# A change to a kernel

A Trainium2 kernel in Tile for eight cores. Each change is traced through the code before it is run; then its result is given, and at the end why.

## The inputs

From the reference program:

~~~python
kernel_name = 'mk_xattn_seq_d2_seqx_r2_433d2f'
~~~

The reference program's inputs, by name, type and shape, before any split over the cores:

~~~text
x: bfloat16 [4, 1024, 512]
ctx_1024: bfloat16 [4, 1024, 512]
L0_xattn_Wq1: bfloat16 [16, 512, 32]
L0_xattn_Wk1: bfloat16 [16, 512, 32]
L0_xattn_Wv1: bfloat16 [16, 512, 32]
L0_xattn_Wq2: bfloat16 [16, 512, 32]
L0_xattn_Wk2: bfloat16 [16, 512, 32]
L0_xattn_Wv2: bfloat16 [16, 512, 32]
L0_xattn_ln1_g: bfloat16 [512]
L0_xattn_ln1_b: bfloat16 [512]
L0_xattn_ln2_g: bfloat16 [512]
L0_xattn_ln2_b: bfloat16 [512]
L0_xattn_ln3_g: bfloat16 [512]
L0_xattn_ln3_b: bfloat16 [512]
L0_xattn_fc1_w: bfloat16 [512, 512]
L0_xattn_fc1_b: bfloat16 [512]
L0_xattn_fc2_w: bfloat16 [512, 512]
L0_xattn_fc2_b: bfloat16 [512]
~~~

## The kernel

This version passes the check below. Parts that the changes do not touch are left out, as marked.

~~~python
import numpy as np
import ml_dtypes
import concourse.bass as bass
import concourse.tile as tile
from concourse import mybir
from concourse.masks import make_identity
from concourse.libnrt import PhysicalAddress, get_dma_mask_from_physical, logical_to_physical_core_id
from concourse.kernels.custom_comms.operand import DstId, remote_transfer
BF = mybir.dt.bfloat16
F32 = mybir.dt.float32
ALU = mybir.AluOpType
ACTF = mybir.ActivationFunctionType
AX = mybir.AxisListType
H, D, DK, S, B = 16, 512, 32, 1024, 4
EPS = 1e-5
NPT = 17
PVLAG = 8
GROUPS = [list(range(8))]
SCALE = 1.0 / np.sqrt(32.0)
SAFE_LO, SAFE_HI = 1e-25, 1e30
def input_shard_spec():
    four = (("core_a", "core_b"), None, None)
    return {"x": four, "ctx_1024": four}
def _consts():
    p = np.arange(128)
    a = p % 64
    i = np.arange(64)
    diag = np.zeros((2, 128, 2, 64), np.float32)
    tidx = np.zeros((2, 128, 8), np.float32)
    tq = np.zeros((2, 128, 2, 4), np.float32)
    tkey = np.zeros((3, S), np.float32)
    for c in range(2):
        off = np.where(p < 64, c, 1 - c)
        tidx[c] = 128 * np.arange(8)[None, :] + 2 * a[:, None] + off[:, None]
        for qs in range(2):
            qoff = c if qs == 0 else 1 - c
            diag[c, :, qs] = (2 * a + off)[:, None] <= (2 * i + qoff)[None, :]
            tq[c, :, qs] = 256 * np.arange(4)[None, :] + 2 * p[:, None] + qoff
        tkey[c] = tidx[c].T.reshape(-1)
    tidx2 = np.zeros((128, 8), np.float32)
    for cp in range(2):
        for m in range(4):
            tidx2[:, cp * 4 + m] = 256 * m + 2 * p + cp
    tkey[2] = tidx2.T.reshape(-1)
    return diag.astype(ml_dtypes.bfloat16), tidx, tidx2, tkey, tq
def kernel(tc, ins, outs):
    nc = tc.nc
    x, ctx = ins["x"], ins["ctx_1024"]
    W = {k: ins["L0_xattn_" + k] for k in (
# ... lines 50 to 53 left out
    par = nc.snap(pid % 2)
# ... lines 55 to 57 left out
    diag_d = nc.inline_tensor(diag_np, name="diagc")
# ... lines 59 to 63 left out
    PE, ACT, DVE, POOL = (mybir.EngineType.PE, mybir.EngineType.Activation,
                          mybir.EngineType.DVE, mybir.EngineType.Pool)
    with ExitStack() as es:
        cp = es.enter_context(tc.tile_pool(name="const", bufs=1))
        big = es.enter_context(tc.tile_pool(name="big", bufs=1))
        stg = es.enter_context(tc.tile_pool(name="stg", bufs=3))
        ptp = es.enter_context(tc.tile_pool(name="pt", bufs=NPT))
        wk = es.enter_context(tc.tile_pool(name="wk", bufs=2))
        sm = es.enter_context(tc.tile_pool(name="sm", bufs=3))
        psp = es.enter_context(tc.tile_pool(name="ps", bufs=1, space=bass.MemoryType.PSUM))
        es.enter_context(tc.manual_schedule(engines={PE, ACT, DVE, POOL}))
        def bank(b, shape, dtype=F32):
            two = int(np.prod(shape[1:])) * (2 if dtype == BF else 4) > 2048
            return psp.tile(shape, dtype, name="bk%d%s" % (b, "w" if two else ""), offset=2048 * b)
        def pair_exchange(moves):
            dsts = [d for d, _ in moves]
            with tc.collective(replica_groups=GROUPS, shared_outs=dsts, sems=2) as cc:
                passed = cc.remote_sem_update_broadcast(cc.sems[1]).ins
                n = 0
                for arm in tc.SwitchCoreId([POOL], n=128):
                    to = logical_to_physical_core_id(arm.logical ^ 1, arm.node_id_4, trn_type="TRN2")
                    mask = get_dma_mask_from_physical(arm.pa.phys, to)
                    pa = PhysicalAddress.from_phys(to)
                    n = len(moves) * bin(mask).count("1")
                    for d, s in moves:
                        cc.remote_dma_fused([remote_transfer(
                            dst_ids=[DstId(rid=pa.rid, pnc=pa.pnc)], dma_engine_mask=mask,
                            remote_sem=cc.sems[0].sem, src=s, dst=d)])
                cc.wait_inc(cc.sems[0], n, acquire=dsts)
                cc.wait_inc(cc.sems[1], passed.remote_sem_inc(), acquire=dsts)
        x_sb = big.tile([128, 8, D], BF, name="x_sb", tag="A")
# ... lines 95 to 98 left out
        def load_half(name, eng, pool, dst=None, which=None):
            t = pool.tile([128, 8, 4, DK], BF, name="wst" if pool is stg else "w_" + name) if dst is None else dst
            wv = W[name].rearrange("(c h) (p j) k -> c p h (j k)", c=2, p=128)
            eng.dma_start(out=t[:].rearrange("p h j k -> p h (j k)") if dst is None else t,
                          in_=wv[bass.ds(par if which is None else which, 1)].squeeze(0))
            return t
        def relayout(dst, src, eng=None):
            (eng or nc.vector).tensor_copy(dst.rearrange("p j (h k) -> p h j k", k=DK), src)
        wk1n = load_half("Wk1", nc.sync, stg)
        wq1n = load_half("Wq1", nc.scalar, stg)
        wv1 = load_half("Wv1", nc.sync, big)
        x0T = cp.tile([128, 4], BF, name="x0T")
        nc.scalar.dma_start(out=x0T[:], in_=x[0, 0].rearrange("(p j) -> p j", p=128))
        diag = cp.tile([128, 2, 64], BF, name="diag")
        nc.scalar.dma_start(out=diag[:], in_=diag_d[bass.ds(par, 1)].squeeze(0))
        tidx = cp.tile([128, 8], F32, name="tidx")
        nc.scalar.dma_start(out=tidx[:], in_=tidx_d[bass.ds(par, 1)].squeeze(0))
        ctx_sb = big.tile([128, 2, 4, D], BF, name="ctx_sb")
        cv = ctx[0].rearrange("(m p two) d -> two p m d", p=128, two=2)
        for c in range(2):
            nc.sync.dma_start(out=ctx_sb[:, c], in_=cv[c])
        xo = big.tile([128, 4, D], BF, name="xo")
        xov = x[0].rearrange("(m p two) d -> two p m d", p=128, two=2)
        wk2n = load_half("Wk2", nc.sync, stg)
        wv2 = load_half("Wv2", nc.sync, big)
        nc.sync.dma_start(out=xo[:], in_=xov[bass.ds(par, 1)].squeeze(0))
        wq2n = stg.tile([128, 16, 4, DK], BF, name="wst")
# ... lines 126 to 128 left out
        for nme in ("fc1_w", "fc2_w"):
            t = stg.tile([128, 4, D], BF, name="wst")
            nc.sync.dma_start(out=t[:], in_=W[nme].rearrange("(c p) i -> p c i", p=128))
            fcn.append(t)
        tidx2 = cp.tile([128, 8], F32, name="tidx2")
        nc.sync.dma_start(out=tidx2[:], in_=tidx2_d[:, :])
        cols = cp.tile([128, 5, 4], BF, name="cols")
# ... lines 136 to 138 left out
        bc = {}
        for nme in ("ln1_g", "ln1_b", "ln2_g", "ln2_b", "fc2_b", "ln3_g", "ln3_b"):
            t = cp.tile([128, D], BF, name="bc_" + nme)
            nc.sync.dma_start(out=t[:], in_=W[nme][:].partition_broadcast(128))
            bc[nme] = t
        ident = cp.tile([128, 128], BF, name="ident")
        make_identity(nc, ident[:])
        ones = cp.tile([128, 128], BF, name="ones")
        nc.vector.memset(ones[:], 1.0)
        mhalf = cp.tile([128, 1], F32, name="mhalf")
        nc.vector.memset(mhalf[:], -0.5)
        colf = cp.tile([128, 5, 4], F32, name="colf")
        def vcopy(o, i):
            nc.vector.tensor_copy(o, i)
        def acopy(o, i):
            nc.scalar.copy(o, i)
        K1T = big.tile([128, 2, S], BF, name="K1T")
        Q1T = big.tile([128, 2, 2, 512], BF, name="Q1T")
        V1 = big.tile([128, 8, 8, 33], BF, name="V1")
        xT = big.tile([128, 4, S], BF, name="xT", tag="E")
        wk1 = big.tile([128, 4, 256], BF, name="wk1")
        wq1 = big.tile([128, 4, 256], BF, name="wq1")
        wk2 = big.tile([128, 4, 256], BF, name="wk2")
        wq2 = big.tile([128, 4, 512], BF, name="wq2")
        ctxT = big.tile([128, 4, S], BF, name="ctxT")
        V2 = [big.tile([128, 8, 8, 33], BF, name="V2_%d" % i) for i in range(2)]
        lens = cp.tile([128, 2, H], F32, name="lens")
        dnx = [0]
        def dn(shape, dtype=F32):
            dnx[0] ^= 1
            return bank(6 + dnx[0], shape, dtype)
        def qcols(k, qs):
            return xT[:, k, :].rearrange("p (j two i) -> p j two i", two=2, i=64)[:, :, qs, :]
        def projT(dst, w, chunk, rhs_of_k, cpy, b=None):
            ps = dn([128, 512]) if b is None else bank(b, [128, 512])
            for k in range(4):
                nc.tensor.matmul(ps[:], w[:, k, 128 * chunk:128 * chunk + 128], rhs_of_k(k),
                                 start=(k == 0), stop=(k == 3))
            cpy(dst, ps[:])
        def k1_half(chunk, half, cpy=vcopy, b=None):
            projT(K1T[:, chunk, half * 512:(half + 1) * 512], wk1, chunk,
                  lambda k: xT[:, k, half * 512:(half + 1) * 512], cpy, b)
        def q1_set(chunk, qs, cpy=vcopy, b=None):
            projT(Q1T[:, qs, chunk, :], wq1, chunk, lambda k: qcols(k, qs), cpy, b)
        def vproj2(dst, w, src, t, cpy=vcopy, b=None):
            ps = dn([128, 2, 256]) if b is None else bank(b, [128, 2, 256])
            for i in range(2):
                for k in range(4):
                    nc.tensor.matmul(ps[:, i, :], src[:, k, (t + i) * 128:(t + i + 1) * 128], w[:, :, k, :],
                                     start=(k == 0), stop=(k == 3))
            cpy(dst[:, t:t + 2, :, 0:32], ps[:].rearrange("p t (h k) -> p t h k", k=32))
        def block_q0(q0, name, n):
            bd = cp.tile([128, n, 4], BF, name="bd_" + name)
            nc.vector.memset(bd[:], 0.0)
            for j in range(4):
                vcopy(bd[32 * j:32 * j + 32, :, j], q0[32 * j:32 * j + 32, :])
            return bd
        def row0_energy(ps, kt, bd, n):
            for t in range(8):
                for ch in range(n):
                    nc.tensor.matmul(ps[:, t, 4 * ch:4 * ch + 4], kt(ch)[:, t * 128:(t + 1) * 128],
                                     bd[:, ch, :], start=True, stop=True)
        def row0_count(ps, n, m1):
            nz = sm.tile([128, 8, H], F32, name="nz")[:, :, 0:n]
            nc.vector.tensor_scalar(nz, ps[:], 0.0, None, op0=ALU.not_equal)
            if m1 is not None:
                nc.vector.tensor_tensor(nz, nz, m1.unsqueeze(2).broadcast_to([128, 8, n]), op=ALU.mult)
            cnt = sm.tile([128, H], F32, name="cnt")[:, 0:n]
            nc.vector.tensor_reduce(cnt, nz.rearrange("p t h -> p h t"), axis=AX.X, op=ALU.add)
            cntb = sm.tile([128, H], BF, name="cntb")[:, 0:n]
            vcopy(cntb, cnt)
            return cntb
        def allsum(cntb, n, b=None):
            pl = dn([128, n]) if b is None else bank(b, [128, n])
            nc.tensor.matmul(pl[:], ones[:], cntb, start=True, stop=True)
            return pl
        def len_mask(pl, n, tix, ln):
            vcopy(ln, pl[:])
            vm = sm.tile([128, 8, H], F32, name="vm")[:, :, 0:n]
            nc.vector.tensor_tensor(vm, tix[:].unsqueeze(2).broadcast_to([128, 8, n]),
                                    ln.unsqueeze(1).broadcast_to([128, 8, n]), op=ALU.is_lt)
            return vm
        def mask_v(V, vm, h0, n, eng):
            eng.tensor_tensor(V[:, :, h0:h0 + n, :], V[:, :, h0:h0 + n, :],
                              vm.unsqueeze(3).broadcast_to([128, 8, n, 33]), op=ALU.mult)
        nc.gpsimd.memset(V1[:, :, :, 32], 1.0)
        nc.gpsimd.memset(V2[0][:, :, :, 32], 1.0)
        for j in range(8):
            ps = bank((6, 7, 4, 5)[j % 4], [128, 4, 128], BF)
            for k in range(4):
                nc.tensor.transpose(ps[:, k, :], x_sb[:, j, k::4], ident[:])
            (acopy if j % 2 else vcopy)(xT[:, :, j * 128:(j + 1) * 128], ps[:])
            if j == 3:
                relayout(wk1[:], wk1n)
                relayout(wq1[:], wq1n)
        k1_half(0, 0, acopy, 6)
        q1_set(0, 1, vcopy, 7)
        k1_half(0, 1, acopy, 4)
        q0ps = bank(5, [128, 2])
        q0 = cp.tile([128, 2], BF, name="q0")
        m0 = cp.tile([128, 4], F32, name="m0")
        def phase1_gen():
            for t in range(0, 8, 2):
                vproj2(V1, wv1, xT, t, vcopy)
                yield
                if t == 2:
                    for ch in range(2):
                        for k in range(4):
                            nc.tensor.matmul(q0ps[:, ch:ch + 1], wq1[:, k, 128 * ch:128 * ch + 128], x0T[:, k:k + 1],
                                             start=(k == 0), stop=(k == 3))
                    vcopy(q0[:], q0ps[:])
                    bd1 = block_q0(q0, "q1", 2)
            k1_half(1, 0)
            yield
            k1_half(1, 1)
            yield
            q1_set(1, 1, acopy)
            yield
            ps = dn([128, 8, 8])
            row0_energy(ps, lambda ch: K1T[:, ch], bd1, 2)
            cb = row0_count(ps, 8, None)
            yield
            q1_set(0, 0, acopy)
            pl = allsum(cb, 8)
            vm = len_mask(pl, 8, tidx, lens[:, 0, 0:8])
            for h0 in (0, 4):
                mask_v(V1, vm[:, :, h0:h0 + 4], h0, 4, nc.vector)
            yield
            q1_set(1, 0, vcopy)
            yield
            for k in range(4):
                ps = dn([128, S], BF)
                for j in range(8):
                    nc.tensor.transpose(ps[:, j * 128:(j + 1) * 128], ctx_sb[:, j // 4, j % 4, k::4], ident[:])
                (acopy if k % 2 else vcopy)(ctxT[:, k, :], ps[:])
                if k == 1:
                    relayout(wk2[:], wk2n)
                yield
            for ch in range(2):
                for half in range(2):
                    projT(K2T[0][:, ch, half * 512:(half + 1) * 512], wk2, ch,
                          lambda k: ctxT[:, k, half * 512:(half + 1) * 512], acopy if half else vcopy)
                    yield
            for t in range(0, 8, 2):
                vproj2(V2[0], wv2, ctxT, t, vcopy)
                yield
            yield
            pair_exchange([(K2T[1], K2T[0]), (V2[1][:], V2[0][:])])
            nc.vector.tensor_reduce(m0[:], xo[:], axis=AX.X, op=ALU.max, apply_absolute_value=True)
            nc.vector.tensor_scalar(m0[:], m0[:], 0.0, None, op0=ALU.is_gt)
            yield
            relayout(wq2[:], wq2n[:])
            vcopy(colf[:], cols[:])
            yield
        fT = [big.tile([128, 4, D], BF, name="fT%d" % n) for n in range(2)]
        def fc_gen():
            for n in range(2):
                for i in range(4):
                    ps = bank(7, [128, 512], BF)
                    for o in range(4):
                        nc.tensor.transpose(ps[:, o * 128:(o + 1) * 128], fcn[n][:, o, i * 128:(i + 1) * 128], ident[:])
                    vcopy(fT[n][:, i, :], ps[:])
                    yield
        def step(g, n=1):
            for _ in range(n):
                if next(g, "end") == "end":
                    return False
            return True
        K2all = big.tile([128, 2, 2, S], BF, name="K2all", tag="A")
        K2T = [K2all[:, i] for i in range(2)]
        z1 = big.tile([128, 4, D], F32, name="z1", tag="C")
        zo = big.tile([128, 4, 256], F32, name="zo")
        zx = big.tile([128, 4, 256], BF, name="zx")
        zr = big.tile([128, 4, 256], BF, name="zr")
        Dall = big.tile([128, 2, 4, H], F32, name="Dall")
        pend = []
        pvt = {}
        def burst1(qs, ch, j):
            w = 512 - 64 * j
            tiles = [bank(2 * p, [128, 2, 512]) for p in range(2)]
            for r in range(4):
                nc.tensor.matmul(tiles[r // 2][:, r % 2, 0:w], K1T[32 * r:32 * r + 32, ch, j * 128:(j + 1) * 128],
                                 Q1T[32 * r:32 * r + 32, qs, ch, 64 * j:512], start=True, stop=True)
            pts = []
            for p in range(2):
                pt = ptp.tile([128, 2, 512], BF, name="pt")
                nc.scalar.activation(pt[:, :, 64 * j:512], tiles[p][:, :, 0:w], ACTF.Exp, scale=SCALE)
                nc.gpsimd.tensor_tensor(pt[:, :, 64 * j:64 * j + 64], pt[:, :, 64 * j:64 * j + 64],
                                        diag[:, qs].unsqueeze(1).broadcast_to([128, 2, 64]), op=ALU.mult)
                if j % 2:
                    nc.gpsimd.memset(pt[:, :, 64 * j - 64:64 * j], 0.0)
                pts.append(pt)
            pend.append((qs, ch, j, pts))
        def evac1(qs, ch, ms):
            nm = len(ms)
            sl = slice(ms[0], ms[0] + nm)
            po = big.tile([128, 2, 4, 2, 33], F32, name="po1")
            for p in range(2):
                (acopy if p else vcopy)(po[:, p, 0:nm], pvt[p][:, sl])
            dst = zo if qs == 0 else zx
            for p in range(2):
                h0 = 4 * ch + 2 * p
                dv = Dall[:, 0, sl, 8 * qs + h0:8 * qs + h0 + 2]
                vcopy(dv, po[:, p, 0:nm, :, 32])
                ri = sm.tile([128, 4, 2], F32, name="ri")
                nc.vector.reciprocal(ri[:, 0:nm], dv)
                nc.vector.tensor_tensor(
                    dst[:, sl, 32 * h0:32 * h0 + 64].rearrange("p m (h k) -> p m h k", h=2),
                    po[:, p, 0:nm, :, 0:32], ri[:, 0:nm].unsqueeze(3).broadcast_to([128, nm, 2, 32]), op=ALU.mult)
        def add_own(m, z1):
            cs = bass.ds(co, 256)
            nc.vector.scalar_tensor_tensor(z1[:, m, cs], zo[:, m, :], m0[:, m:m + 1], xo[:, m, cs],
                                           op0=ALU.mult, op1=ALU.add)
        def add_recv(m, z1):
            cs = bass.ds(cn, 256)
            nc.vector.scalar_tensor_tensor(z1[:, m, cs], zr[:, m, :], m0[:, m:m + 1], xo[:, m, cs],
                                           op0=ALU.mult, op1=ALU.add)
        co = nc.snap(par * 256)
        cn = nc.snap(npar * 256)
        def pv1(qs, ch, j, pts):
            for p in range(2):
                if j == 0:
                    pvt[p] = bank(4 + p, [128, 4, 2, 33])
                pv = pvt[p]
                for m in range(j // 2, 4):
                    for h in range(2):
                        nc.tensor.matmul(pv[:, m, h, :], pts[p][:, h, m * 128:(m + 1) * 128],
                                         V1[:, j, 4 * ch + 2 * p + h, :],
                                         start=(j == 0 and m == 0 and h == 0), stop=(j == 7 and h == 1),
                                         skip_group_check=True)
            if (qs, ch) != (0, 1):
                if j == 7:
                    evac1(qs, ch, [0, 1, 2, 3])
            elif j % 2:
                m = j // 2
                evac1(0, 1, [m])
                add_own(m, z1)
                ln1(m)
                if m:
                    q2(m - 1)
        def ln_stats(y):
            st = sm.tile([128, 6], F32, name="st")
            nc.vector.bn_stats(st[:], y)
            mv = sm.tile([128, 2], F32, name="mv")
            nc.vector.bn_aggr(mv[:], st[:])
            nc.vector.tensor_scalar(mv[:, 1:2], mv[:, 1:2], EPS, None, op0=ALU.add)
            rs = sm.tile([128, 1], F32, name="rs")
            nc.gpsimd.tensor_tensor(rs[:], mv[:, 1:2], mhalf[:], op=ALU.pow)
            return mv, rs
        def ln_apply(o, y, mv, rs, g, b):
            nc.vector.scalar_tensor_tensor(y, y, mv[:, 0:1], bc[g][:], op0=ALU.subtract, op1=ALU.mult)
            nc.vector.scalar_tensor_tensor(o, y, rs[:], bc[b][:], op0=ALU.mult, op1=ALU.add)
        def transpose4(src_bf, strided, b):
            ps = bank(b, [128, 512], BF)
            for k in range(4):
                s = src_bf[:, k::4] if strided else src_bf[:, k * 128:(k + 1) * 128]
                nc.tensor.transpose(ps[:, k * 128:(k + 1) * 128], s, ident[:])
            return ps
        def evac_gb(ps, ig, name, engs):
            xt = wk.tile([128, 4, 128], BF, name=name)
            for k in range(4):
                src = ps[:, k * 128:(k + 1) * 128]
                if engs[k] == "A":
                    nc.scalar.activation(xt[:, k, :], src, ACTF.Identity, scale=colf[:, ig, k:k + 1],
                                         bias=colf[:, ig + 1, k:k + 1])
                else:
                    nc.vector.tensor_scalar(xt[:, k, :], src, colf[:, ig, k:k + 1], colf[:, ig + 1, k:k + 1],
                                            op0=ALU.mult, op1=ALU.add)
            return xt
        x1b = big.tile([128, 4, D], BF, name="x1b")
        mine = cp.tile([128, 8], BF, name="mine")
        m1o = cp.tile([128, 4], F32, name="m1o")
        Q2T = big.tile([128, 4, 512], BF, name="Q2T")
        absj = cp.tile([128, D], BF, name="absj")
        def ln1(m, zt=None):
            zt = z1 if zt is None else zt
            mv, rs = ln_stats(zt[:, m, :])
            ln_apply(x1b[:, m, :], zt[:, m, :], mv, rs, "ln1_g", "ln1_b")
            nc.scalar.activation(absj[:], x1b[:, m, :], ACTF.Abs, accum_out=m1o[:, m:m + 1])
        def q2(m):
            ps = transpose4(x1b[:, m, :], True, 7)
            xt = wk.tile([128, 4, 128], BF, name="xt")
            acopy(xt[:], ps[:].rearrange("p (k t) -> p k t", k=4))
            ps = bank(6, [128, 512])
            for ch in range(4):
                for k in range(4):
                    nc.tensor.matmul(ps[:, ch * 128:(ch + 1) * 128], wq2[:, k, 128 * ch:128 * ch + 128], xt[:, k, :],
                                     start=(k == 0), stop=(k == 3))
            vcopy(Q2T[:, :, m * 128:(m + 1) * 128], ps[:].rearrange("p (c t) -> p c t", c=4))
        def k2ch(ch):
            return K2T[ch // 2][:, ch % 2]
        extra = cp.tile([128, H], F32, name="extra")
        every = cp.tile([128, 8, 8], BF, name="every")
        m1k = cp.tile([128, 8], F32, name="m1k")
        def share_row0():
            nc.vector.tensor_scalar(m1o[:], m1o[:], 0.0, None, op0=ALU.is_gt)
            vcopy(mine[:, 0:4], m1o[:])
            vcopy(mine[:, 4:8], Q2T[:, :, 0])
            with tc.collective(replica_groups=GROUPS, shared_outs=[every[:]], sems=1) as cc:
                (recv,) = cc.sems
                inc = cc.remote_dma_broadcast_einops(every[:], mine[:], remote_sem=recv, repeat="R p f -> S p R f")
                cc.wait_inc(recv, inc, acquire=[every[:]])
        def cross_mask_gen():
            sel = cp.tile([128, 2, 8], BF, name="sel")
            vcopy(sel[:], every[:].rearrange("p (b c) f -> p b c f", c=2)[:, bass.ds(bat, 1)].squeeze(1))
            vcopy(m1k[:].rearrange("p (c m) -> p c m", c=2), sel[:, :, 0:4])
            q02 = cp.tile([128, 2, 2], BF, name="q02")
            q0v = sel[:, 0, 4:8].rearrange("p (a c) -> p a c", a=2)
            vcopy(q02[:, 0, :], q0v[:, bass.ds(par, 1)].squeeze(1))
            vcopy(q02[:, 1, :], q0v[:, bass.ds(npar, 1)].squeeze(1))
            bd2 = block_q0(q02[:].rearrange("p a c -> p (a c)"), "q2", 4)
            yield
            ps = bank(7, [128, 8, H])
            row0_energy(ps, k2ch, bd2, 4)
            cb = row0_count(ps, H, m1k[:])
            yield
            pl = allsum(cb, H, 7)
            vm2 = len_mask(pl, H, tidx2, lens[:, 1, :])
            kv = sm.tile([128, 8, H], F32, name="kv")
            nc.vector.tensor_tensor(kv[:], vm2, m1k[:].unsqueeze(2).broadcast_to([128, 8, H]), op=ALU.mult)
            for g, eng in ((0, nc.vector), (1, nc.gpsimd), (2, nc.vector), (3, nc.gpsimd)):
                mask_v(V2[g // 2], kv[:, :, 4 * g:4 * g + 4], 4 * (g % 2), 4, eng)
            ex = sm.tile([128, 8, H], F32, name="ex")
            nc.vector.tensor_tensor(ex[:], vm2, kv[:], op=ALU.subtract)
            exc = sm.tile([128, H], F32, name="exc")
            nc.vector.tensor_reduce(exc[:], ex[:].rearrange("p t h -> p h t"), axis=AX.X, op=ALU.add)
            excb = sm.tile([128, H], BF, name="excb")
            vcopy(excb[:], exc[:])
            yield
            pse = allsum(excb[:], H, 7)
            vcopy(extra[:], pse[:])
            yield
        scr = [0]
        def next_sc(shape):
            t = bank(2 * (scr[0] % 3), shape)
            scr[0] += 1
            return t
        z2s = {}
        pv2t = [None]
        def burst2(m, ch, half, mid):
            tiles = [next_sc([128, 2, 4, 128]) for _ in range(2)]
            kt = k2ch(ch)
            for tt in range(4):
                t = half * 4 + tt
                for r in range(4):
                    nc.tensor.matmul(tiles[r // 2][:, r % 2, tt, :], kt[32 * r:32 * r + 32, t * 128:(t + 1) * 128],
                                     Q2T[32 * r:32 * r + 32, ch, m * 128:(m + 1) * 128], start=True, stop=True)
            pts = []
            for p in range(2):
                pt = ptp.tile([128, 2, 4, 128], BF, name="pt")
                nc.scalar.activation(pt[:], tiles[p][:], ACTF.Exp, scale=SCALE)
                pts.append(pt)
                if p == 0:
                    for f in mid:
                        f()
            pend.append((m, ch, half, pts))
        def pv2(m, ch, half, pts):
            if ch % 2 == 0 and half == 0:
                pv2t[0] = bank(6, [128, 8, 33])
            pv = pv2t[0]
            for r in range(4):
                for tt in range(4):
                    t = half * 4 + tt
                    hh = 4 * (ch % 2) + r
                    nc.tensor.matmul(pv[:, hh, :], pts[r // 2][:, r % 2, tt, :], V2[ch // 2][:, t, hh, :],
                                     start=(hh == 0 and t == 0), stop=(t == 7), skip_group_check=True)
            if ch % 2 == 1 and half == 1:
                oc = ch // 2
                if oc == 0:
                    z2s[m] = wk.tile([128, D], F32, name="z2")
                po = wk.tile([128, 8, 33], F32, name="po")
                vcopy(po[:], pv[:])
                dsl = Dall[:, 1, m, 8 * oc:8 * oc + 8]
                nc.vector.tensor_tensor(dsl, po[:, :, 32], extra[:, 8 * oc:8 * oc + 8], op=ALU.add)
                ri = sm.tile([128, 8], F32, name="ri2")
                nc.vector.reciprocal(ri[:], dsl)
                nc.vector.tensor_scalar(ri[:], ri[:], m1o[:, m:m + 1], None, op0=ALU.mult)
                zz = wk.tile([128, 8, 32], F32, name="zz")
                nc.vector.tensor_tensor(zz[:], po[:, :, 0:32], ri[:].unsqueeze(2).broadcast_to([128, 8, 32]), op=ALU.mult)
                add2(m, oc, zz[:].rearrange("p h k -> p (h k)"))
                if oc == 1:
                    chains.append(post(m))
                    if m == 3:
                        chains.append(flag_gen())
        def add2(m, oc, zz):
            cs = bass.ds(cn if oc else co, 256)
            nc.vector.tensor_tensor(z2s[m][:, cs], zz, x1b[:, m, cs], op=ALU.add)
        chains = []
        mids = []
        ga_tags = ["E", "C", "E", "C"]
        def post(m):
            tail = m == 3
            z2 = z2s[m]
            mv, rs = ln_stats(z2[:])
            xh = wk.tile([128, D], BF, name="xh")
            nc.vector.tensor_scalar(xh[:], z2[:], mv[:, 0:1], rs[:], op0=ALU.subtract, op1=ALU.mult)
            if not tail:
                yield
                yield
            ps = transpose4(xh, False, 7)
            xt = evac_gb(ps, 1, "xt", "AVAV" if tail else "VVVV")
            x2 = wk.tile([128, D], BF, name="x2")
            ln_apply(x2[:], z2[:], mv, rs, "ln2_g", "ln2_b")
            x2b = wk.tile([128, D], BF, name="x2b")
            nc.vector.scalar_tensor_tensor(x2b[:], bc["fc2_b"][:], m0[:, m:m + 1], x2[:], op0=ALU.mult, op1=ALU.add)
            yield
            ps = bank(7, [128, 512])
            hT = wk.tile([128, 4, 128], BF, name="hT")
            for o in range(4):
                for i in range(4):
                    nc.tensor.matmul(ps[:, o * 128:(o + 1) * 128], fT[0][:, i, o * 128:(o + 1) * 128], xt[:, i, :],
                                     start=(i == 0), stop=(i == 3))
            for o in range(4):
                src = ps[:, o * 128:(o + 1) * 128]
                if tail and o % 2 == 0:
                    nc.scalar.activation(hT[:, o, :], src, ACTF.Relu, bias=colf[:, 0, o:o + 1])
                else:
# ... lines 556 to 560 left out
            y3 = wk.tile([128, D], F32, name="y3")
            nc.vector.scalar_tensor_tensor(y3[:], ps2[:], m0[:, m:m + 1], x2b[:], op0=ALU.mult, op1=ALU.add)
            mv, rs = ln_stats(y3[:])
            xh = wk.tile([128, D], BF, name="xh")
            nc.vector.tensor_scalar(xh[:], y3[:], mv[:, 0:1], rs[:], op0=ALU.subtract, op1=ALU.mult)
            if not tail:
                yield
                yield
            ps = transpose4(xh, True, 7)
            xt3 = evac_gb(ps, 3, "xt3", "AVAV" if tail else "VVVV")
            x3 = wk.tile([128, D], BF, name="x3")
            ln_apply(x3[:], y3[:], mv, rs, "ln3_g", "ln3_b")
            yield
            s1 = next_sc([128, S])
            nm = sm.tile([128, 1], F32, name="nm")
            for half in range(2):
                for k in range(4):
                    nc.tensor.matmul(s1[:, half * 512:(half + 1) * 512], xt3[:, k, :],
                                     ctxT[:, k, half * 512:(half + 1) * 512], start=(k == 0), stop=(k == 3))
            pr = wk.tile([128, S], BF, name="pr")
            rsum = sm.tile([128, 1], F32, name="rsum")
# ... lines 582 to 589 left out
            pT = wk.tile([128, S], BF, name="pT")
# ... lines 591 to 596 left out
            rr = sm.tile([128, 1], F32, name="rr")
            nc.vector.reciprocal(rr[:], rsum[:])
            ob = wk.tile([128, D], BF, name="ob")
# ... lines 600 to 602 left out
            ga = big.tile([128, 8, D], BF, name="ga", tag=ga_tags[m])
# ... lines 604 to 610 left out
        flagi = cp.tile([128, 1], mybir.dt.int32, name="flagi")
        def flag_gen():
            lo = sm.tile([128, 128], F32, name="lo")
# ... lines 614 to 616 left out
            okm = sm.tile([128, 1], F32, name="okm")
            nc.vector.tensor_reduce(okm[:], lo[:], axis=AX.X, op=ALU.min)
            bad = cp.tile([128, 2], BF, name="bad")
            nc.vector.tensor_scalar(bad[:], okm[:].broadcast_to([128, 2]), 0.5, None, op0=ALU.is_lt)
            yield
            bads = cp.tile([128, 8, 2], BF, name="bads")
# ... lines 623 to 627 left out
            yield
            fps = bank(6, [128, 16])
            nc.tensor.matmul(fps[:], ones[:], bads[:].rearrange("p r f -> p (r f)"), start=True, stop=True)
            fm = sm.tile([128, 1], F32, name="fm")
            nc.vector.tensor_reduce(fm[:], fps[:], axis=AX.X, op=ALU.max)
            vcopy(flagi[:], fm[:])
            yield
        bg = phase1_gen()
        LAG1 = 6
        for sl in range(32):
            qs, ch, j = 1 - sl // 16, (sl // 8) % 2, sl % 8
            burst1(qs, ch, j)
            step(bg, 2 if sl < 5 else 1)
            lag = LAG1 if sl < 24 else min(LAG1, max(1, 31 - sl))
            if sl == 4:
                step(bg)
            if sl == 27:
                for m in range(4):
                    add_recv(m, z1)
            while len(pend) > lag:
                pv1(*pend.pop(0))
            if sl == 22:
                pair_exchange([(zr[:], zx[:])])
        while step(bg):
            pass
        while pend:
            pv1(*pend.pop(0))
        def bubble_gen():
            share_row0()
            yield
            q2(3)
            yield
            yield from fcg
            yield from cross_mask_gen()
        fcg = fc_gen()
        bg = bubble_gen()
        q2(2)
        for sl in range(32):
            mid, mids = mids, []
            burst2(sl // 8, (sl % 8) // 2, sl % 2, mid)
            step(bg, 3 if sl < 3 else 1)
            lag = PVLAG if sl < 10 else max(1, PVLAG - (sl - 9))
            while len(pend) > lag:
                pv2(*pend.pop(0))
            chains = [c for c in chains if step(c)]
        while step(bg):
            pass
        while pend:
            pv2(*pend.pop(0))
        while chains:
            for f in mids:
                f()
            mids = []
            chains = [c for c in chains if step(c)]
        def attn_max(e, pen, qt, kt, vt, tkey, lim, mrow, z, mk):
# ... lines 683 to 692 left out
            nm = sm.tile([128, 1], F32, name="nm")
            nc.vector.tensor_reduce(nm[:], e[:], axis=AX.X, op=ALU.max, negate=True)
            nc.vector.tensor_scalar(nm[:], nm[:], float(SCALE), None, op0=ALU.mult)
            P = ptp.tile([128, S], BF, name="pt")
            den = sm.tile([128, 1], F32, name="rsum")
# ... lines 698 to 701 left out
            PT = ptp.tile([128, S], BF, name="pt")
# ... lines 703 to 709 left out
        with tc.If(flag > 0):
            lenm = sm.tile([128, 2, H], F32, name="lenm")
            tq = sm.tile([128, 2, 4], F32, name="tq")
            nc.sync.dma_start(out=tq[:], in_=tq_d[bass.ds(par, 1)].squeeze(0))
            tkey = stg.tile([128, S], F32, name="wst")
            pen = stg.tile([128, S], F32, name="wst")
            mrow = stg.tile([128, S], F32, name="wst")
            e = big.tile([128, S], F32, name="e_max", tag="E")
            nc.sync.dma_start(out=tkey[:], in_=tkey_d[bass.ds(par, 1), :].squeeze(0).partition_broadcast(128))
            nc.vector.tensor_scalar(lenm[:, 0, 0:8], lens[:, 0, 0:8], -1.0, None, op0=ALU.add)
            z1s = big.tile([128, 4, D], F32, name="z1", tag="C")
            ga_tags[:] = "CCCC"
            for qs in (1, 0):
                for m in range(4):
                    for h in range(8):
                        ch, r = h // 4, h % 4
                        lim = sm.tile([128, 1], F32, name="nm1")
# ... lines 727 to 741 left out
            for t in range(8):
                dg = wk.tile([128, 128], BF, name="xh")
# ... lines 744 to 754 left out
            for m in range(4):
                z2s[m] = wk.tile([128, D], F32, name="z2")
                for oc in range(2):
                    zz = wk.tile([128, 8, 32], F32, name="zz")
# ... lines 759 to 769 left out
~~~

## The check

Each version is built for the chip and then run in the instruction-level simulator with its race detector on. The run must end, and the outputs must be finite and agree with the reference within bounds. A version can fail by a data race, a semaphore race, a deadlock, NaN or inf, wrong values, a read of memory that it has not written, or a refusal by the build. The simulator fills memory that was never written with NaN and refuses most reads of bytes that still belong to an earlier tile. Tile gives a tile its slot at its first write; tiles of one tag take their slots in the order in which the code first writes them, while other ready work may be reordered; a deadlock over slots is found when the kernel is built. The race detector takes semaphore waits and drains, with what follows from them, as order. Queue order serves between TensorE's matmuls and transposes, except in the row-tile case below; on another engine it does not order a compute instruction's write after an earlier compute instruction's read, whatever the distance. It also counts as data races, when nothing orders them, two engines on one PSUM bank and 32-partition quadrant, reads included; two matmuls from different row tiles of one tiling mode into one bank and quadrant; and two Pool instructions in which different Q7 cores both read or both write the same 16 partitions, the cores being counted from each operand's start partition. A wait on an engine's compute instruction covers its earlier compute instructions. Most reads of SBUF or PSUM bytes last written under another tensor's name are refused, padding included.

## Change 1, to the kernel above

~~~diff
--- before.py
+++ after.py
@@ -13,8 +13,8 @@
 AX = mybir.AxisListType
 H, D, DK, S, B = 16, 512, 32, 1024, 4
 EPS = 1e-5
-NPT = 17
-PVLAG = 8
+NPT = 16
+PVLAG = 7
 GROUPS = [list(range(8))]
 SCALE = 1.0 / np.sqrt(32.0)
 SAFE_LO, SAFE_HI = 1e-25, 1e30
@@ -25,7 +25,7 @@
     p = np.arange(128)
     a = p % 64
     i = np.arange(64)
-    diag = np.zeros((2, 128, 2, 64), np.float32)
+    diag = np.zeros((2, 128, 2, 2, 64), np.float32)
     tidx = np.zeros((2, 128, 8), np.float32)
     tq = np.zeros((2, 128, 2, 4), np.float32)
     tkey = np.zeros((3, S), np.float32)
@@ -34,7 +34,7 @@
         tidx[c] = 128 * np.arange(8)[None, :] + 2 * a[:, None] + off[:, None]
         for qs in range(2):
             qoff = c if qs == 0 else 1 - c
-            diag[c, :, qs] = (2 * a + off)[:, None] <= (2 * i + qoff)[None, :]
+            diag[c, :, qs] = ((2 * a + off)[:, None] <= (2 * i + qoff)[None, :])[:, None]
             tq[c, :, qs] = 256 * np.arange(4)[None, :] + 2 * p[:, None] + qoff
         tkey[c] = tidx[c].T.reshape(-1)
     tidx2 = np.zeros((128, 8), np.float32)
@@ -109,8 +109,8 @@
         wv1 = load_half("Wv1", nc.sync, big)
         x0T = cp.tile([128, 4], BF, name="x0T")
         nc.scalar.dma_start(out=x0T[:], in_=x[0, 0].rearrange("(p j) -> p j", p=128))
-        diag = cp.tile([128, 2, 64], BF, name="diag")
-        nc.scalar.dma_start(out=diag[:], in_=diag_d[bass.ds(par, 1)].squeeze(0))
+        diag = cp.tile([128, 2, 128], BF, name="diag")
+        nc.scalar.dma_start(out=diag[:], in_=diag_d[bass.ds(par, 1)].squeeze(0).rearrange("p q a i -> p q (a i)"))
         tidx = cp.tile([128, 8], F32, name="tidx")
         nc.scalar.dma_start(out=tidx[:], in_=tidx_d[bass.ds(par, 1)].squeeze(0))
         ctx_sb = big.tile([128, 2, 4, D], BF, name="ctx_sb")
@@ -178,6 +178,13 @@
         def k1_half(chunk, half, cpy=vcopy, b=None):
             projT(K1T[:, chunk, half * 512:(half + 1) * 512], wk1, chunk,
                   lambda k: xT[:, k, half * 512:(half + 1) * 512], cpy, b)
+        def q1_part(chunk, qs, part, cpy=vcopy, b=None):
+            ps = dn([128, 256]) if b is None else bank(b, [128, 256])
+            for k in range(4):
+                v = xT[:, k, :].rearrange("p (j two i) -> p j two i", two=2, i=64)
+                nc.tensor.matmul(ps[:], wq1[:, k, 128 * chunk:128 * chunk + 128], v[:, 4 * part:4 * part + 4, qs, :],
+                                 start=(k == 0), stop=(k == 3))
+            cpy(Q1T[:, qs, chunk, 256 * part:256 * part + 256], ps[:])
         def q1_set(chunk, qs, cpy=vcopy, b=None):
             projT(Q1T[:, qs, chunk, :], wq1, chunk, lambda k: qcols(k, qs), cpy, b)
         def vproj2(dst, w, src, t, cpy=vcopy, b=None):
@@ -223,17 +230,23 @@
                               vm.unsqueeze(3).broadcast_to([128, 8, n, 33]), op=ALU.mult)
         nc.gpsimd.memset(V1[:, :, :, 32], 1.0)
         nc.gpsimd.memset(V2[0][:, :, :, 32], 1.0)
-        for j in range(8):
+        def x_tile(j, cpy):
             ps = bank((6, 7, 4, 5)[j % 4], [128, 4, 128], BF)
             for k in range(4):
                 nc.tensor.transpose(ps[:, k, :], x_sb[:, j, k::4], ident[:])
-            (acopy if j % 2 else vcopy)(xT[:, :, j * 128:(j + 1) * 128], ps[:])
-            if j == 3:
-                relayout(wk1[:], wk1n)
-                relayout(wq1[:], wq1n)
+            cpy(xT[:, :, j * 128:(j + 1) * 128], ps[:])
+        for j in range(4):
+            x_tile(j, acopy if j % 2 else vcopy)
+        relayout(wk1[:], wk1n)
+        relayout(wq1[:], wq1n)
+        for j in range(4, 6):
+            x_tile(j, acopy)
         k1_half(0, 0, acopy, 6)
-        q1_set(0, 1, vcopy, 7)
-        k1_half(0, 1, acopy, 4)
+        q1_part(0, 1, 0, vcopy, 7)
+        k1_half(1, 0, acopy, 0)
+        q1_part(1, 1, 0, vcopy, 1)
+        for j in range(6, 8):
+            x_tile(j, acopy if j == 6 else vcopy)
         q0ps = bank(5, [128, 2])
         q0 = cp.tile([128, 2], BF, name="q0")
         m0 = cp.tile([128, 4], F32, name="m0")
@@ -248,11 +261,12 @@
                                              start=(k == 0), stop=(k == 3))
                     vcopy(q0[:], q0ps[:])
                     bd1 = block_q0(q0, "q1", 2)
-            k1_half(1, 0)
+            k1_half(0, 1)
             yield
             k1_half(1, 1)
             yield
-            q1_set(1, 1, acopy)
+            q1_part(0, 1, 1)
+            q1_part(1, 1, 1)
             yield
             ps = dn([128, 8, 8])
             row0_energy(ps, lambda ch: K1T[:, ch], bd1, 2)
@@ -273,6 +287,9 @@
                 (acopy if k % 2 else vcopy)(ctxT[:, k, :], ps[:])
                 if k == 1:
                     relayout(wk2[:], wk2n)
+                if k == 3:
+                    relayout(wq2[:], wq2n[:])
+                    vcopy(colf[:], cols[:])
                 yield
             for ch in range(2):
                 for half in range(2):
@@ -284,11 +301,6 @@
                 yield
             yield
             pair_exchange([(K2T[1], K2T[0]), (V2[1][:], V2[0][:])])
-            nc.vector.tensor_reduce(m0[:], xo[:], axis=AX.X, op=ALU.max, apply_absolute_value=True)
-            nc.vector.tensor_scalar(m0[:], m0[:], 0.0, None, op0=ALU.is_gt)
-            yield
-            relayout(wq2[:], wq2n[:])
-            vcopy(colf[:], cols[:])
             yield
         fT = [big.tile([128, 4, D], BF, name="fT%d" % n) for n in range(2)]
         def fc_gen():
@@ -313,38 +325,36 @@
         Dall = big.tile([128, 2, 4, H], F32, name="Dall")
         pend = []
         pvt = {}
-        def burst1(qs, ch, j):
-            w = 512 - 64 * j
+        def burst1(qs, m, ch, js):
+            d = 64 if js[0] == 2 * m + 1 else 0
+            n = 128 * len(js)
             tiles = [bank(2 * p, [128, 2, 512]) for p in range(2)]
-            for r in range(4):
-                nc.tensor.matmul(tiles[r // 2][:, r % 2, 0:w], K1T[32 * r:32 * r + 32, ch, j * 128:(j + 1) * 128],
-                                 Q1T[32 * r:32 * r + 32, qs, ch, 64 * j:512], start=True, stop=True)
+            for i, j in enumerate(js):
+                o = d if i == 0 else 0
+                for r in range(4):
+                    nc.tensor.matmul(tiles[r // 2][:, r % 2, 128 * i + o:128 * i + 128],
+                                     K1T[32 * r:32 * r + 32, ch, j * 128:(j + 1) * 128],
+                                     Q1T[32 * r:32 * r + 32, qs, ch, m * 128 + o:m * 128 + 128], start=True, stop=True)
             pts = []
             for p in range(2):
                 pt = ptp.tile([128, 2, 512], BF, name="pt")
-                nc.scalar.activation(pt[:, :, 64 * j:512], tiles[p][:, :, 0:w], ACTF.Exp, scale=SCALE)
-                nc.gpsimd.tensor_tensor(pt[:, :, 64 * j:64 * j + 64], pt[:, :, 64 * j:64 * j + 64],
-                                        diag[:, qs].unsqueeze(1).broadcast_to([128, 2, 64]), op=ALU.mult)
-                if j % 2:
-                    nc.gpsimd.memset(pt[:, :, 64 * j - 64:64 * j], 0.0)
+                if d:
+                    nc.gpsimd.memset(pt[:, :, 0:64], 0.0)
+                nc.scalar.activation(pt[:, :, d:n], tiles[p][:, :, d:n], ACTF.Exp, scale=SCALE)
+                if d:
+                    nc.gpsimd.tensor_tensor(pt[:, :, 64:192], pt[:, :, 64:192],
+                                            diag[:, qs].unsqueeze(1).broadcast_to([128, 2, 128]), op=ALU.mult)
                 pts.append(pt)
-            pend.append((qs, ch, j, pts))
-        def evac1(qs, ch, ms):
-            nm = len(ms)
-            sl = slice(ms[0], ms[0] + nm)
-            po = big.tile([128, 2, 4, 2, 33], F32, name="po1")
-            for p in range(2):
-                (acopy if p else vcopy)(po[:, p, 0:nm], pvt[p][:, sl])
-            dst = zo if qs == 0 else zx
-            for p in range(2):
-                h0 = 4 * ch + 2 * p
-                dv = Dall[:, 0, sl, 8 * qs + h0:8 * qs + h0 + 2]
-                vcopy(dv, po[:, p, 0:nm, :, 32])
-                ri = sm.tile([128, 4, 2], F32, name="ri")
-                nc.vector.reciprocal(ri[:, 0:nm], dv)
-                nc.vector.tensor_tensor(
-                    dst[:, sl, 32 * h0:32 * h0 + 64].rearrange("p m (h k) -> p m h k", h=2),
-                    po[:, p, 0:nm, :, 0:32], ri[:, 0:nm].unsqueeze(3).broadcast_to([128, nm, 2, 32]), op=ALU.mult)
+            pend.append((qs, m, ch, js, pts))
+        units = []
+        for qs in (1, 0):
+            for m in range(4):
+                for ch in range(2):
+                    if m < 2:
+                        units.append((qs, m, ch, [1, 0] if m == 0 else [3, 2, 0, 1]))
+                    else:
+                        units.append((qs, m, ch, [0, 1, 2, 3]))
+                        units.append((qs, m, ch, [5, 4] if m == 2 else [7, 6, 4, 5]))
         def add_own(m, z1):
             cs = bass.ds(co, 256)
             nc.vector.scalar_tensor_tensor(z1[:, m, cs], zo[:, m, :], m0[:, m:m + 1], xo[:, m, cs],
@@ -355,27 +365,25 @@
                                            op0=ALU.mult, op1=ALU.add)
         co = nc.snap(par * 256)
         cn = nc.snap(npar * 256)
-        def pv1(qs, ch, j, pts):
-            for p in range(2):
-                if j == 0:
-                    pvt[p] = bank(4 + p, [128, 4, 2, 33])
-                pv = pvt[p]
-                for m in range(j // 2, 4):
-                    for h in range(2):
-                        nc.tensor.matmul(pv[:, m, h, :], pts[p][:, h, m * 128:(m + 1) * 128],
-                                         V1[:, j, 4 * ch + 2 * p + h, :],
-                                         start=(j == 0 and m == 0 and h == 0), stop=(j == 7 and h == 1),
-                                         skip_group_check=True)
-            if (qs, ch) != (0, 1):
-                if j == 7:
-                    evac1(qs, ch, [0, 1, 2, 3])
-            elif j % 2:
-                m = j // 2
-                evac1(0, 1, [m])
-                add_own(m, z1)
-                ln1(m)
-                if m:
-                    q2(m - 1)
+        def pv1(qs, m, ch, js, pts):
+            first, last = js[0] in (0, 1, 3), js[0] == 2 * m + 1
+            if ch == 0 and first:
+                pvt[0] = bank(4 + m % 2, [128, 8, 33])
+            pv = pvt[0]
+            for r in range(4):
+                for i, j in enumerate(js):
+                    nc.tensor.matmul(pv[:, 4 * ch + r, :], pts[r // 2][:, r % 2, i * 128:(i + 1) * 128],
+                                     V1[:, j, 4 * ch + r, :], start=(ch == 0 and r == 0 and first and i == 0),
+                                     stop=(last and i == len(js) - 1), skip_group_check=True)
+            if ch == 1 and last:
+                dv = Dall[:, 0, m, 8 * qs:8 * qs + 8]
+                vcopy(dv, pv[:, :, 32])
+                ri = sm.tile([128, 8], F32, name="ri")
+                nc.vector.reciprocal(ri[:], dv)
+                nc.vector.tensor_tensor((zx if qs else zo)[:, m, :].rearrange("p (h k) -> p h k", k=32),
+                                        pv[:, :, 0:32], ri[:].unsqueeze(2).broadcast_to([128, 8, 32]), op=ALU.mult)
+                if qs == 0:
+                    add_own(m, z1)
         def ln_stats(y):
             st = sm.tile([128, 6], F32, name="st")
             nc.vector.bn_stats(st[:], y)
@@ -386,8 +394,12 @@
             nc.gpsimd.tensor_tensor(rs[:], mv[:, 1:2], mhalf[:], op=ALU.pow)
             return mv, rs
         def ln_apply(o, y, mv, rs, g, b):
-            nc.vector.scalar_tensor_tensor(y, y, mv[:, 0:1], bc[g][:], op0=ALU.subtract, op1=ALU.mult)
-            nc.vector.scalar_tensor_tensor(o, y, rs[:], bc[b][:], op0=ALU.mult, op1=ALU.add)
+            nc.vector.scalar_tensor_tensor(y, y, mv[:, 0:1], g, op0=ALU.subtract, op1=ALU.mult)
+            nc.vector.scalar_tensor_tensor(o, y, rs[:], b, op0=ALU.mult, op1=ALU.add)
+        def gain_bias(o, xh, g, b, eng):
+            t = wk.tile([128, D], F32, name="gb")
+            eng.tensor_tensor(t[:], xh[:], g, op=ALU.mult)
+            eng.tensor_tensor(o[:], t[:], b, op=ALU.add)
         def transpose4(src_bf, strided, b):
             ps = bank(b, [128, 512], BF)
             for k in range(4):
@@ -409,12 +421,11 @@
         mine = cp.tile([128, 8], BF, name="mine")
         m1o = cp.tile([128, 4], F32, name="m1o")
         Q2T = big.tile([128, 4, 512], BF, name="Q2T")
-        absj = cp.tile([128, D], BF, name="absj")
         def ln1(m, zt=None):
             zt = z1 if zt is None else zt
             mv, rs = ln_stats(zt[:, m, :])
-            ln_apply(x1b[:, m, :], zt[:, m, :], mv, rs, "ln1_g", "ln1_b")
-            nc.scalar.activation(absj[:], x1b[:, m, :], ACTF.Abs, accum_out=m1o[:, m:m + 1])
+            ln_apply(x1b[:, m, :], zt[:, m, :], mv, rs, bc["ln1_g"][:], bc["ln1_b"][:])
+            nc.vector.tensor_reduce(m1o[:, m:m + 1], x1b[:, m, :], axis=AX.X, op=ALU.max, apply_absolute_value=True)
         def q2(m):
             ps = transpose4(x1b[:, m, :], True, 7)
             xt = wk.tile([128, 4, 128], BF, name="xt")
@@ -428,6 +439,7 @@
         def k2ch(ch):
             return K2T[ch // 2][:, ch % 2]
         extra = cp.tile([128, H], F32, name="extra")
+        bb = cp.tile([128, 4, D], BF, name="bb")
         every = cp.tile([128, 8, 8], BF, name="every")
         m1k = cp.tile([128, 8], F32, name="m1k")
         def share_row0():
@@ -528,6 +540,7 @@
         ga_tags = ["E", "C", "E", "C"]
         def post(m):
             tail = m == 3
+            reng = nc.vector if tail else nc.gpsimd
             z2 = z2s[m]
             mv, rs = ln_stats(z2[:])
             xh = wk.tile([128, D], BF, name="xh")
@@ -537,10 +550,8 @@
                 yield
             ps = transpose4(xh, False, 7)
             xt = evac_gb(ps, 1, "xt", "AVAV" if tail else "VVVV")
-            x2 = wk.tile([128, D], BF, name="x2")
-            ln_apply(x2[:], z2[:], mv, rs, "ln2_g", "ln2_b")
             x2b = wk.tile([128, D], BF, name="x2b")
-            nc.vector.scalar_tensor_tensor(x2b[:], bc["fc2_b"][:], m0[:, m:m + 1], x2[:], op0=ALU.mult, op1=ALU.add)
+            gain_bias(x2b, xh, bc["ln2_g"][:], bb[:, m, :], reng)
             yield
             ps = bank(7, [128, 512])
             hT = wk.tile([128, 4, 128], BF, name="hT")
@@ -569,7 +580,7 @@
             ps = transpose4(xh, True, 7)
             xt3 = evac_gb(ps, 3, "xt3", "AVAV" if tail else "VVVV")
             x3 = wk.tile([128, D], BF, name="x3")
-            ln_apply(x3[:], y3[:], mv, rs, "ln3_g", "ln3_b")
+            gain_bias(x3, xh, bc["ln3_g"][:], bc["ln3_b"][:], nc.gpsimd)
             yield
             s1 = next_sc([128, S])
             nm = sm.tile([128, 1], F32, name="nm")
@@ -634,38 +645,46 @@
             yield
         bg = phase1_gen()
         LAG1 = 6
-        for sl in range(32):
-            qs, ch, j = 1 - sl // 16, (sl // 8) % 2, sl % 8
-            burst1(qs, ch, j)
-            step(bg, 2 if sl < 5 else 1)
-            lag = LAG1 if sl < 24 else min(LAG1, max(1, 31 - sl))
-            if sl == 4:
-                step(bg)
-            if sl == 27:
-                for m in range(4):
-                    add_recv(m, z1)
-            while len(pend) > lag:
+        for sl, u in enumerate(units):
+            burst1(*u)
+            step(bg, 2 if sl < 4 else 1)
+            while len(pend) > (LAG1 if sl < 18 else max(1, 23 - sl)):
                 pv1(*pend.pop(0))
-            if sl == 22:
+            if sl == 14:
+                nc.vector.tensor_reduce(m0[:], xo[:], axis=AX.X, op=ALU.max, apply_absolute_value=True)
+                nc.vector.tensor_scalar(m0[:], m0[:], 0.0, None, op0=ALU.is_gt)
+            if sl == 18:
                 pair_exchange([(zr[:], zx[:])])
+            if sl >= 20:
+                nc.gpsimd.tensor_scalar(bb[:, sl - 20, :], bc["fc2_b"][:], m0[:, sl - 20:sl - 19], None, op0=ALU.mult)
+            if sl >= 21:
+                add_recv(sl - 21, z1)
+                ln1(sl - 21)
         while step(bg):
             pass
         while pend:
             pv1(*pend.pop(0))
+        add_recv(3, z1)
+        ln1(3)
         def bubble_gen():
             share_row0()
+            q2(1)
+            yield
+            q2(2)
             yield
             q2(3)
             yield
             yield from fcg
             yield from cross_mask_gen()
+            for m in range(4):
+                nc.gpsimd.tensor_tensor(bb[:, m, :], bb[:, m, :], bc["ln2_b"][:], op=ALU.add)
         fcg = fc_gen()
         bg = bubble_gen()
-        q2(2)
+        q2(0)
         for sl in range(32):
             mid, mids = mids, []
             burst2(sl // 8, (sl % 8) // 2, sl % 2, mid)
-            step(bg, 3 if sl < 3 else 1)
+            step(bg, 2 if sl < 6 else 1)
             lag = PVLAG if sl < 10 else max(1, PVLAG - (sl - 9))
             while len(pend) > lag:
                 pv2(*pend.pop(0))
~~~

### Trace

**1. The diff, hunk by hunk.**
- `NPT` 17→16, `PVLAG` 8→7: slots of tag `pt`, lag of `pv2`.
- `diag`: constant now (2,128,2,2,64), tile [128,2,128], new rearrange in its DMA.
- `q1_part`: half of `q1_set`; 256 columns of `Q1T`.
- `x_tile` and prologue: banks 6,7,4,5, and new uses of banks 0 and 1.
- `phase1_gen`: projections regrouped; `wq2`/`colf` moved to `k == 3`; `m0` moved to the main loop.
- `burst1`, `units`, `pv1`: new tiling by query block m; `evac1` and `po1` dropped.
- `ln_apply` takes APs; new `gain_bias` (tag `gb`); `absj` dropped; `m1o` by max.
- New `bb`; `post` uses it; `x2` dropped.
- Main loop: 24 units, the `zx` exchange at sl 18; `bubble_gen` and its step counts changed.

**2. diag.** `diag[c, :, qs]` has shape (128,2,64) and receives `[:, None]` of (128,64), which broadcasts. After `squeeze(0)` the source is p q a i, flattened to [128,2,128], the tile's shape. Both halves of the last dim hold the same mask.

**3. Are K1T and Q1T written before each burst?** `units` has 2+2+4+4 = 12 per qs, so 24. Before the loop: K1T chunks 0 and 1 at j 0–3, and Q1T qs 1 at columns 0–255, all from x tiles 0–3. Units 0–3 (m 0 and 1) need no more. Unit 4 (m=2, `[0, 1, 2, 3]`) needs Q1T columns 256–383, unit 5 needs K1T j 5 and 4. With two steps for sl<4, eight steps run by the end of sl 3: vproj four times (q0 inside step 3), `k1_half(0, 1)`, `k1_half(1, 1)`, both `q1_part(.., 1, 1)`, row0 count. All precede unit 4. qs 0 starts at sl 12; `q1_set(0,0)` and `q1_set(1,0)` run at sl 4 and 5.

**4. Is V1 masked before pv1?** Step 9 (sl 4) holds `mask_v`. The first pop needs more than six pending, at sl 6.

**5. burst1 masks.** For m=1, `[3, 2, 0, 1]`: d=64, n=512. Block 3 writes columns 64–127 (upper queries), block 2 writes 128–255. Exp covers 64–511, the Pool memset 0–63, and the multiplication 64–191: the diagonal of block 3, then the lower half of block 2. Columns 192–255 are wholly visible. For m=0, n=256, and `pv1` reads only two column blocks. No byte is read unwritten. The `[0, 1, 2, 3]` units have d=0.

**6. PSUM in burst1.** Row tile r writes `tiles[r // 2][:, r % 2, ...]`, so r 0–3 own banks 0–3, and a second j reuses the same row tile's bank. `start=True` clears bits, not data, and nothing accumulates there. The prologue's `bk0` and `bk1` are evacuated before `bk0w` replaces them; this overlap of names at one offset has the same form as `bk4`/`bk5` under `bk4w`.

**7. pv1 accumulation.** `first` is js[0] in (0,1,3), `last` is 2m+1. For m=2, ch 0: `[0..3]` first, `[5,4]` last; then ch 1. The only start is ch 0, r 0, i 0; it clears the whole bank's bits over the quadrants written, as the Trainium skill's PSUM page states. Other heads find clear bits, overwrite, then add. Banks alternate 4, 5 by m, and units of one m are contiguous, so one `pvt[0]` suffices. The three DVE reads come after the last matmul; each takes one PSUM input, which that page permits.

**8. Are zx, zo, z1, m0 ready in time?** At sl 17, 18−6 = 12 units are popped, so `zx` is complete before the exchange at sl 18. At sl 18 the lag is 5: units up to 13, the first `add_own`, after `m0` at sl 14. `add_recv(0)` at sl 21 has unit 13; `add_recv(1)` at sl 22 needs unit 15 (popped sl 19); `add_recv(2)` at sl 23 needs unit 19 (sl 21: 22−2 = 20 popped). m=3 follows the drain. `zr` is acquired at sl 18.

**9. Exchange order.** The K2 exchange falls at step 24. Steps 1–8 take sl 0–3, so step 24 is sl 19, after the `zx` exchange. The order is swapped on every core alike, each exchange has its own ready update and waits, and Pool work behind it is symmetric. No cycle appears.

**10. Moved wq2 and colf.** `wst` has three slots: wk1n, wq1n, wk2n, then wq2n, fc1, fc2. fc2 waits for `relayout(wk2...)` at k=1, earlier on DVE than `colf` at k=3. If `cols` queues behind fc2, no cycle forms.

**11. pt slots.** Phase 1 peaks at 7 units, 14 tiles. In phase 2 seven pending plus the new one give 16 = `NPT`. No exp needs a later `pv2`.

**12. Is V2 masked before pv2?** The bubble: step 1 share and q2(1), 2 q2(2), 3 q2(3), 4–11 `fc_gen`, 12 bd2, 13 energies, 14 `mask_v`, 15 extra, 16 the `bb` addition. Twelve steps run by sl 5, so step 14 is sl 7. With `PVLAG` 7 the first pop is also sl 7, but after `step`. The margin is zero, yet the order is right. `extra` (sl 8) is first read with unit 3, popped at sl 10. `bb` ends at sl 9; `post(0)` begins at sl 12.

**13. share_row0.** `q2(0)` writes `Q2T[:, :, 0]` before the loop, and `ln1(3)` completes `m1o`. Max of absolute values against 0 agrees with the sum's test. `q2(1)` precedes sl 8.

**14. bb and gain_bias.** All four `bb` slices are written at sl 20–23. `fc2_b*m0 + ln2_b + xh*g` equals the former sum; xh is bf16, a small rounding. Pool operands are all SBUF. `gb` tiles are released at once by the second op. `xh` now has a Pool reader, issued in the transpose's step, before any later reuse. `post` is partly unseen.

**15. Space.** Visible bytes per partition, padded to 32: const 13280, big 105344, stg 12288, pt 32768, wk 38976, sm 9792; total 212448. Growth is bb 4096 + gb 4096 + diag 256 less x2 2048, absj 1024, po1 2112, pt 2048 = 1216. Against about 208 KiB about 400 remain. Left-out lines could hold further small names, so this stays open.

**16. Weighing.** No printed line shows an ordering or value fault. The riskiest access is `pv2` reading V2 at sl 7, closed by `step(bg, 2 if sl < 6 else 1)` standing before the pop. The remaining doubt is the space total, a build refusal if it overflows. The forecast is a pass.

Verdict before the run: it passes the check (chance of passing: 77 in 100).

### Result

The version passed the check.

## Why change 1 passed

A near version read memory that it had not written, or went out of bounds:

~~~text
concourse.bass_interp.WorkerFailure: Worker process crashed during simulation: 1 (exit code 1), 2 (exit code 1), 3 (exit code 1), 4 (exit code 1), 5 (exit code 1), 6 (exit code 1), 7 (exit code 1), 8 (exit code 1)
Worker 1 raised RuntimeError: Attempt to read data for sbuf tensor z1_341 (id: 50) accessed memory that's partially uninitialized
(The other workers' errors are in this exception's `raised`, and on stderr.)
~~~

From that version to this one:

~~~diff
--- before.py
+++ after.py
@@ -302,6 +302,4 @@
             yield
             pair_exchange([(K2T[1], K2T[0]), (V2[1][:], V2[0][:])])
-            nc.vector.tensor_reduce(m0[:], xo[:], axis=AX.X, op=ALU.max, apply_absolute_value=True)
-            nc.vector.tensor_scalar(m0[:], m0[:], 0.0, None, op0=ALU.is_gt)
             yield
         fT = [big.tile([128, 4, D], BF, name="fT%d" % n) for n in range(2)]
@@ -387,5 +385,4 @@
                 if qs == 0:
                     add_own(m, z1)
-                    ln1(m)
         def ln_stats(y):
             st = sm.tile([128, 6], F32, name="st")
@@ -652,15 +649,22 @@
             burst1(*u)
             step(bg, 2 if sl < 4 else 1)
-            while len(pend) > LAG1:
+            while len(pend) > (LAG1 if sl < 18 else max(1, 23 - sl)):
                 pv1(*pend.pop(0))
-            if sl == 19:
+            if sl == 14:
+                nc.vector.tensor_reduce(m0[:], xo[:], axis=AX.X, op=ALU.max, apply_absolute_value=True)
+                nc.vector.tensor_scalar(m0[:], m0[:], 0.0, None, op0=ALU.is_gt)
+            if sl == 18:
                 pair_exchange([(zr[:], zx[:])])
             if sl >= 20:
-                add_recv(sl - 20, z1)
                 nc.gpsimd.tensor_scalar(bb[:, sl - 20, :], bc["fc2_b"][:], m0[:, sl - 20:sl - 19], None, op0=ALU.mult)
+            if sl >= 21:
+                add_recv(sl - 21, z1)
+                ln1(sl - 21)
         while step(bg):
             pass
         while pend:
             pv1(*pend.pop(0))
+        add_recv(3, z1)
+        ln1(3)
         def bubble_gen():
             share_row0()
~~~

The delicate place is `z1`. Each block needs both halves, written by `add_own` (columns `co`) and `add_recv` (columns `cn`), before `ln1` reads `zt[:, m, :]`.

In the near version `ln1(m)` stood inside `pv1` straight after `add_own(m, z1)`, while `add_recv(sl - 20, z1)` ran in the main loop from sl 20. With a fixed lag of 6, the unit completing m=0 of qs 0 (unit 13) was popped at sl 19, so `ln1(0)` read a half-written `z1` one slot before `add_recv(0)`. That fits the message, partially uninitialized `z1_341`.

This version removes `ln1` from `pv1` and puts `ln1(sl - 21)` directly under `add_recv(sl - 21, z1)`, with `add_recv(3, z1)` and `ln1(3)` after the drain. The shrinking lag `max(1, 23 - sl)` pops unit 13 at sl 18, unit 15 at sl 19 and unit 19 at sl 21, so `add_own` for m 0, 1, 2 precedes sl 21, 22, 23. `m0` is computed at sl 14, ahead of the first `add_own`.

The deciding rule, that most reads of unwritten bytes are refused, comes from the check and the message.

On a chip. No chip run of this version is shown, and a pass in the simulator leaves that open.

The trace in hindsight. The forecast was right. Step 8 decided it: `zx` complete by sl 17, `m0` at sl 14, and unit 13, 15, 19 popped at sl 18, 19, 21 recount correctly. It listed `add_own` and `add_recv`, but left the half-row read by `ln1` implicit.

Step 12 recounts correctly. `bubble_gen` yields three times before `yield from fcg`, so `fc_gen` takes steps 4–11, bd2 is step 12, the energies 13, `mask_v` 14 (sl 7), `extra` 15 (sl 8) and the `bb` addition 16 (sl 9). The first `pv2` pop, at sl 7, is therefore issued after `mask_v`, so the order is right, and step 16 is right where it calls that access closed. The pass shows only that the values stayed within the bounds for the inputs that were run; inputs with masked keys are not shown. `extra` is ready for unit 3 at sl 10, and `bb` for `post(0)`, which begins at sl 12.

Step 7 is false in "The three DVE reads": only `vcopy` and the `tensor_tensor` read PSUM, while the reciprocal reads `Dall` in SBUF; its conclusion holds.

Step 15's sum counted only the printed tiles and left the total open; the result settles that the build found space. The `post` doubt in step 14 is settled for the simulator.

To carry over. When a row is assembled from two writers, one of them fed by a remote exchange, check that the reader of the whole row is issued after both writers for every block index, counting the pops that the lag allows.
